# A change to a kernel

A Trainium2 kernel in raw Bass. Each change is traced through the code before it is run; then its result is given, and at the end why.

## The inputs

The reference program's inputs, by name, type and shape:

~~~text
x: float32 [3125, 128]
src: int32 [53125]
dst: int32 [53125]
L0_gnn_W: float32 [128, 128]
L0_gnn_b: float32 [128]
L0_gnn_gamma: float32 [128]
L0_gnn_beta: float32 [128]
L1_gnn_gcn_w: float32 [128, 128]
L1_gnn_gcn_b: float32 [128]
L1_gnn_gat_w: float32 [128, 256]
L1_gnn_att_src: float32 [2, 128]
L1_gnn_att_dst: float32 [2, 128]
L1_gnn_gat_b: float32 [128]
L1_gnn_ln_gamma: float32 [128]
L1_gnn_ln_beta: float32 [128]
L2_gnn_W: float32 [5, 256, 256]
L2_gnn_w_ih: float32 [768, 256]
L2_gnn_w_hh: float32 [768, 256]
L2_gnn_b_ih: float32 [768]
L2_gnn_b_hh: float32 [768]
L2_gnn_l0_w: float32 [256, 384]
L2_gnn_l0_b: float32 [256]
L2_gnn_l1_w: float32 [128, 256]
L2_gnn_l1_b: float32 [128]
L3_gnn_W_map: float32 [128, 128]
L3_gnn_b_map: float32 [128]
L3_gnn_W1: float32 [128, 64]
L3_gnn_att_src1: float32 [8, 8]
L3_gnn_att_dst1: float32 [8, 8]
L3_gnn_b1: float32 [64]
L3_gnn_W2: float32 [64, 128]
L3_gnn_att_src2: float32 [1, 128]
L3_gnn_att_dst2: float32 [1, 128]
L3_gnn_b2: float32 [128]
~~~

## The kernel

This version passes the check below. Parts that the changes do not touch are left out, as marked.

~~~python
from contextlib import ExitStack
import numpy as np
import concourse.bass as bass
from concourse import mybir
F32 = mybir.dt.float32
BF16 = mybir.dt.bfloat16
I32 = mybir.dt.int32
F16 = mybir.dt.float16
ALU = mybir.AluOpType
ACT = mybir.ActivationFunctionType
AX = mybir.AxisListType
P = 128
N = 3125
E = 53125
D = 128
NT = -(-N // P)
NP = NT * P
# ... lines 18 to 21 left out
ER = ET * P // EPR
ETR = EPR // P
REAL = ET + NT - 1
KJ = 8
KP = 59
STEPS = KP * KJ
HEADS = 8
ROWS = 64 + HEADS
SUMS = ROWS + HEADS + 1
EG = 11
BIG = 1e30
NEG = 0.2
EPS = 1e-5
S2 = 256
LAYERS = 5
W = 16
NW = 196
ND = NW * W
ROW = NT * W
SE = 256
NS = ET * P // SE
# ... lines 43 to 45 left out
BP = BK * BJ
# ... lines 47 to 49 left out
SRING = 8
CRING = 6
DG = 5
WORD = 4096
MC = 448
NMC = ND // MC
GT = 3
NGC = 8
# ... lines 58 to 64 left out
        self.fetched = nc.alloc_semaphore(name + "_fetched")
# ... lines 66 to 68 left out
        self.floor = None
    def together(self):
        return _Together(self)
# ... lines 72 to 75 left out
    def op(self, engine, build):
        self._queue(engine, build, 0)
    def dma(self, engine, out, in_):
        self._queue(engine, lambda e: e.dma_start(out, in_), 1)
# ... lines 80 to 83 left out
    def run(self, *lanes):
        chains = (self,) + lanes
        queues = {k: sorted(((at, n, need, build, kind) for n, c in enumerate(chains)
                             for at, need, build, kind in c.queues[k]), key=lambda q: q[:2]) for k in "ptvas"}
        for c in chains:
            c.queues, c.queued = {k: [] for k in "ptvas"}, 0
        def wait(e, c, need, seen):
            for sem, n, was in zip((c.done, c.landed, c.fetched), need, seen):
                if n > was:
                    e.wait_ge(sem, n)
            return tuple(map(max, need, seen))
        def emit(e, queue):
            seen = [(0, 0, 0)] * len(chains)
            for _, n, need, build, kind in queue:
                c = chains[n]
                seen[n] = wait(e, c, need, seen[n])
                build(e).then_inc((c.done, c.landed, c.fetched)[kind], 16 if kind else 1)
        with self.nc.Block() as block:
            @block.gpsimd
            def _(e):
                emit(e, queues["p"])
            @block.tensor
            def _(e):
                emit(e, queues["t"])
            @block.vector
            def _(e):
                emit(e, queues["v"])
            @block.scalar
            def _(e):
                emit(e, queues["a"])
            @block.sync
            def _(e):
                emit(e, queues["s"])
                for c in chains:
                    wait(e, c, c.counts, (0, 0, 0))
# ... lines 119 to 122 left out
        self.chain.floor = self.chain.counts
    def __exit__(self, *_):
        self.chain.floor = None
def node_rows(dram):
    return dram.rearrange("(t p) w -> p t w", p=P)
def grid(ap, at, rows, width, pitch=EPR):
    return bass.AP(ap.tensor, ap.offset + at, [[pitch, rows], [1, width]])
def half_way(lo, hi):
    return lo + 4 * ((hi - lo + 4) // 8)
def over_nodes(ap, nt=NT):
    return ap.unsqueeze(1).to_broadcast([ap.shape[0], nt, ap.shape[1]])
def over_features(ap, w):
    return ap.unsqueeze(2).to_broadcast([ap.shape[0], ap.shape[1], w])
class EdgeTables:
    def __init__(self, k, st, ps):
        nc = k.nc
        self.k, self.ps = k, ps
        sb = lambda name, shape, dt=F32: k.sb("tables_" + name, shape, dt, st)
        self.si, self.di = sb("src", [ER, EPR], I32), sb("dst", [ER, EPR + 2], I32)
        self.pack = sb("pack", [ER, ETR, 4, P])
        self.first, self.first_f = sb("first", [ER, ETR], I32), sb("first_f", [ER, ETR])
# ... lines 144 to 149 left out
        self.win_r = sb("win_r", [1, STEPS])
        self.rows = sb("rows", [P, KJ, 4 * P])
        self.place_r, self.valid_r, self.start_r, self.last_r = (sb(w, [KP, KJ, P]) for w in (
            "place_r", "valid_r", "start_r", "last_r"))
# ... lines 154 to 162 stand in the diff
        e.iota(self.step_row[:], [[1, STEPS]], base=0, channel_multiplier=0, **small)
        e.iota(self.step_c[:], [[KP, KJ]], base=0, channel_multiplier=1, **small).then_inc(self.drawn, 1)
        e.wait_ge(self.made, 7)
        e.wait_ge(self.stored, 16)
        for j in range(KJ):
# ... lines 168 to 174 stand in the diff
        e.dma_start(self.di[:, 1:rest + 1], grid(dst, 0, ER, rest)).then_inc(self.loaded, 16)
        e.dma_start(self.di[0:whole, rest + 1:EPR + 1], grid(dst, rest, whole, EPR - rest)).then_inc(self.loaded, 16)
        e.dma_start(self.si[:, 0:rest], grid(src, 0, ER, rest)).then_inc(self.loaded, 16)
# ... lines 178 to 190 stand in the diff
        e.memset(self.di[:], NP)
        e.memset(self.tile_i[:], 0)
        e.memset(self.si[:], 0).then_inc(made, 1)
        e.memset(self.one[:], 1.0)
        e.wait_ge(self.loaded, 6 * 16)
# ... lines 196 to 210 left out
        e.wait_ge(self.counted, 1)
        e.tensor_scalar(self.tile_i[0:KP, :], ps[0:KP, 7, 480:480 + KJ], -1.0, None, ALU.add).then_inc(made, 1)
        e.tensor_scalar(self.tile_c[:], ps[0:KP, 7, 480:480 + KJ], -1.0, None, ALU.add)
# ... lines 214 to 222 stand in the diff
            inst = e.tensor_scalar(self.place_r[:, j, :], self.rows[0:KP, j, P:2 * P], self.win128[:, j:j + 1], None, ALU.subtract)
        e.tensor_tensor(self.bf[:], part(1), self.win128[:].unsqueeze(2).to_broadcast([KP, KJ, P]), ALU.subtract).then_inc(made, 1)
        e.wait_ge(made, 11)
        e.tensor_scalar(self.valid_r[:], self.place_r[:], 0.0, None, ALU.is_ge).then_inc(made, 1)
# ... lines 227 to 236 left out
        e.tensor_reduce(self.any_f[:, 1, :], k.cut_last[:], AX.X, ALU.min).then_inc(made, 1)
        e.wait_ge(made, 16)
        e.tensor_copy(self.any8[:], self.any_f[:].unsqueeze(3).to_broadcast([KP, 2, KJ, 8])).then_inc(made, 1)
    def vector_steps(self, e):
        k, ps = self.k, self.ps
# ... lines 242 to 257 stand in the diff
        for g in range(ETR):
            e.matmul(ps[0:1, 7, 0:STEPS], self.one[0:ER, :], self.reached[:, g, :], start=g == 0, stop=g == ETR - 1)
# ... lines 260 to 264 left out
    def tensor_turn(self, e):
        ps, ident = self.ps, self.k.ident
# ... lines 267 to 275 left out
class Kernel:
    def __init__(self, nc, ins, out):
        self.nc, self.ins, self.out = nc, ins, out
        self.stack = ExitStack()
# ... lines 280 to 283 left out
    def sb(self, what, shape, dt=F32, stack=None, side=None):
        return (stack or self.stack).enter_context(self.nc.sbuf_tensor(self.name(what), shape, dt, side=side))
    def far(self, what, shape, dt=F32, stack=None):
        return self.sb(what, shape, dt, stack, "right")
    def dram(self, what, shape, dt=F32):
        return self.nc.dram_tensor(self.name(what), shape, dt, kind="Internal").ap()
    def psum(self, stack, shape=(P, 8, 512)):
        return stack.enter_context(self.nc.psum_tensor(self.name("psum"), list(shape), F32))
    def constants(self):
        sb = self.sb
        self.ident = sb("ident", [P, P])
        self.iota = sb("iota", [P, P])
        self.pidx = sb("pidx", [P, 1])
        self.ones = sb("ones", [P, P])
# ... lines 298 to 303 left out
        self.lanes = ((Chain(self.nc, "low"), 0, SPLIT), (Chain(self.nc, "high"), SPLIT, NT))
# ... lines 305 to 313 left out
        with c.together():
            c.op("p", lambda e: e.affine_select(out=self.ident[:], in_=self.ident[:], compare_op=ALU.not_equal,
# ... lines 316 to 330 stand in the diff
        st = ExitStack()
        keyt, lowt = self.sb("keyt", [P, 2, BP], F32, st), self.sb("lowt", [P, 2, BP], F32, st)
# ... lines 333 to 335 left out
        tile_i, before = self.sb("node_tile", [P, NT], I32, st), self.sb("node_before", [P, NT], F32, st)
# ... lines 337 to 339 left out
        ps = self.psum(st)
# ... lines 341 to 343 left out
        folded = self.sb("folded", [P, 2, 2, 3 * S2], F32, st)
        fold_loaded = nc.alloc_semaphore("fold_loaded")
# ... lines 346 to 351 left out
    def adjacency_tables(self, ps, keyt, lowt, keep_r, dest_r, seam_r, iota_hot, iota_low, nodes, norm, fold):
        nc = self.nc
        st = ExitStack()
        sb = lambda *a: self.sb(*a, stack=st)
        src, dst = self.ins["src"], self.ins["dst"]
        whole, rest = E // EPR, E % EPR
        table = self.dram("edge_pairs", [NS, SE], I32)
        si, di = sb("src_i", [ER, EPR], I32), sb("dst_i", [ER, EPR], I32)
        pack, dst_f = sb("pairs", [ER, EPR], I32), sb("dst_f", [ER, EPR])
        first, first_f = sb("first", [ER, 2], I32), sb("first_f", [ER, 2])
# ... lines 362 to 368 left out
        win_r, final, dest = sb("win_r", [1, BP]), sb("final", [1, BP]), sb("dest", [1, BP])
# ... lines 370 to 373 left out
        (loaded, stored, fetched, counted, made, turned, taken) = (nc.alloc_semaphore("pairs_" + n) for n in (
            "loaded", "stored", "fetched", "counted", "made", "turned", "taken"))
        drawn, nodes_in = nc.alloc_semaphore("pairs_drawn"), nc.alloc_semaphore("nodes_in")
        node, node_tile, before, dst_rows = nodes
# ... lines 378 to 383 left out
        stats, both = sb("first_stats", [P, NT, 6]), sb("first_both", [P, NT, 2])
        numbered, spread, compared, tiled, normed, rooted, listed = (nc.alloc_semaphore("nodes_" + n) for n in (
            "numbered", "spread", "compared", "tiled", "normed", "rooted", "listed"))
        flat = ps[:].rearrange("p b n -> p (b n)")
# ... lines 388 to 545 left out
        st = ExitStack()
# ... lines 547 to 551 left out
        hots, made, evicted, again, mended = (nc.alloc_semaphore("counts_" + n) for n in (
            "hots", "made", "evicted", "again", "mended"))
        stored = [nc.alloc_semaphore(f"counts_stored{s}") for s in range(SRING)]
# ... lines 555 to 557 left out
        node, node_tile, before, dst_rows = nodes
# ... lines 559 to 561 left out
        until, after = self.sb("node_until", [P, NT], F32, st), self.sb("node_after", [P, NT], F32, st)
        step_on = self.sb("node_step_on", [P, 2, P], F32, st)
        brought, under, summed, ended, moved, degree = (nc.alloc_semaphore("degree_" + n) for n in (
            "brought", "under", "summed", "ended", "moved", "degree"))
        parts = NT // DG
        wih, wl, folded, fold_loaded = fold
        folds, kept = nc.alloc_semaphore("fold_made"), nc.alloc_semaphore("fold_kept")
# ... lines 569 to 713 left out
        st = ExitStack()
        parts = self.sb("gcn_parts", [P, NT, 3, D], BF16, st)
        cols = self.sb("gcn_adj", [P, 2, MC // W, ROW], F16, st)
        sums = self.sb("gcn_sums", [P, 2, MC], F32, st)
        grp = 5
        near, far, agg, summed, turned, added, ended = (nc.alloc_semaphore(self.name("gcn_" + n)) for n in (
            "near", "far", "agg", "summed", "turned", "added", "ended"))
        loaded = [nc.alloc_semaphore(self.name(f"gcn_loaded{s}")) for s in range(2)]
# ... lines 722 to 766 left out
                def turn(c):
                    e.wait_ge(summed, c + 1)
                    if c >= 2:
                        e.wait_ge(added, c - 1)
                    for q, (t, p) in enumerate(tiles[c]):
                        mm = e.transpose(ps[0:p, 2 + c % 2, q * P:(q + 1) * P], sums[:, c % 2, q * P:q * P + p], self.ident[:])
                    mm.then_inc(turned, 1)
# ... lines 774 to 789 left out
    def run_lanes(self, *others):
        (low, _, _), (high, _, _) = self.lanes
        low.run(high, *others)
    def to_features(self, ps, h, ht, width=D):
        flat = ps[:].rearrange("p b n -> p (b n)")
        for c, lo, hi in self.lanes:
            def turn(e, lo=lo, hi=hi):
                for t in range(lo, hi):
                    last = e.transpose(flat[0:width, t * P:(t + 1) * P], h[:, t, :], self.ident[:])
                return last
            c.op("t", turn)
            mid = half_way(lo, hi)
            with c.together():
                for engine, t0, t1 in (("v", lo, mid), ("a", mid, hi)):
                    at = slice(t0 * P, t1 * P)
                    c.op(engine, lambda e, engine=engine, at=at:
                         (e.copy if engine == "a" else e.tensor_copy)(ht[0:width, at], flat[0:width, at]))
    def layer_norm(self, st, x, d, gamma=None, beta=None):
        stats = self.sb("stats", [P, NT, 6], F32, st)
        both = self.sb("mean_var", [P, NT, 2], F32, st)
        scale, shift = self.sb("scale", [P, NT], F32, st), self.sb("shift", [P, NT], F32, st)
        for c, lo, hi in self.lanes:
# ... lines 812 to 839 left out
    def row(self, name, st, parts=P):
        v = self.ins[name]
        if len(v.shape) == 2:
            v = v.rearrange("h c -> (h c)")
        t = self.sb(name, [parts, v.shape[0]], F32, st)
        self.c.dma("s", t[:], v.partition_broadcast(parts))
        return t
    def columns(self, name, st):
        v = self.ins[name]
        t = self.sb(name, [P, v.shape[0] // P], F32, st)
        for j in range(v.shape[0] // P):
            self.c.dma("s", t[:, j:j + 1], v[j * P:(j + 1) * P].rearrange("(p a) -> p a", a=1))
        return t
    def matrix(self, name, st):
        v = self.ins[name]
        k, w = v.shape
        if k <= P:
            t = self.sb(name, [k, w], F32, st)
            self.c.dma("s", t[:], v)
        else:
            t = self.sb(name, [P, k // P, w], F32, st)
            for j in range(k // P):
                self.c.dma("s", t[:, j, :], v[j * P:(j + 1) * P, :])
        return t
    def gcn(self, h, weight, bias, out):
        c = self.c
        st = ExitStack()
        ps = self.psum(st)
# ... lines 868 to 870 left out
        inner = ExitStack()
        own = self.sb("own", [P, NT, D], F32, st)
        ht = self.sb("ht", [P, NP], F32, inner)
        c.run()
        self.to_features(ps, h, ht)
        flat = ps[:].rearrange("p b n -> p (b n)")[:, 0:NP].rearrange("p (t w) -> p t w", w=D)
        for lane, lo, hi in self.lanes:
# ... lines 878 to 889 left out
    def attention_weights(self, st, weight, att_src, att_dst, heads, per):
        c = self.c
        kdim = self.ins[weight].shape[0]
        w = self.sb("w", [kdim, heads * per], F32, st)
        both = self.sb("att", [kdim, 2, heads * per], F32, st)
        prod = self.sb("prod", [kdim, 2, heads, per], F32, st)
        wa = self.sb("wa", [kdim, 2, heads], F32, st)
        def queue():
            with c.together():
                c.dma("s", w[:], self.ins[weight])
                for n, a in enumerate((att_src, att_dst)):
                    c.dma("s", both[:, n, :], self.ins[a].rearrange("h c -> (h c)").partition_broadcast(kdim))
            with c.together():
                for n in range(2):
                    c.op("v", lambda e, n=n: e.tensor_tensor(prod[:, n, :, :].rearrange("p h c -> p (h c)"), w[:],
# ... lines 905 to 980 stand in the diff
            at = slice(lo, hi)
            lane.op("v", lambda e, at=at: e.reciprocal(recip[:, at, :], hx[:, at, 64:72]))
            lane.op("v", lambda e, at=at: e.tensor_tensor(
                heads[:, at], heads[:, at],
# ... lines 985 to 993 stand in the diff
        place = self.sb("edge_place", [P, 2, EG * P], BF16, st)
# ... lines 995 to 1011 left out
        placed, fetched = ([nc.alloc_semaphore(f"edge_{n}{b}") for b in range(2)] for n in ("placed", "fetched"))
        flat = ps[:].rearrange("p b n -> p (b n)")
# ... lines 1014 to 1025 left out
        with nc.Block() as block:
# ... lines 1027 to 1044 left out
            def _(e):
# ... lines 1046 to 1069 left out
                def join_sums(c):
# ... lines 1071 to 1076 left out
                    e.tensor_tensor(part[:, :, 64:72], part[:, :, 64:72], ease[:, 1], ALU.mult).then_inc(joined, 1)
                    e.wait_ge(joined, 2 * c + 1)
# ... lines 1079 to 1084 stand in the diff
                        compare(g)
                        if g > (due[c - 1] if c else 0):
# ... lines 1087 to 1150 left out
            def _(e):
# ... lines 1152 to 1176 left out
                e.wait_ge(rising, KJ)
                e.activation(ease, fall[:], ACT.Exp).then_inc(eased, 1)
            @block.tensor
            def _(e):
                out_regs = [e.alloc_register(self.name("edge_out_reg")) for _ in range(4)]
# ... lines 1182 to 1187 stand in the diff
                        e.wait_ge(hots_t, g + 1)
                        if g >= 2:
                            e.wait_ge(added, g - 1)
                        for s in range(EG):
                            k = g * EG + s
                            if k % 4 == 0:
                                e.load(tab_regs, tab_r[0:1, k:k + 4])
                                of = [e.snap(r, min_val=0, max_val=3 * HEADS * (NT - 1)) for r in tab_regs]
# ... lines 1196 to 1224 left out
                    for s in range(n):
# ... lines 1226 to 1229 left out
                        mm = e.matmul(flat[:, bass.ds(to[k % 4], SUMS)], hot[:, s, :], rows[:, c % 2, s, :], start=False,
                                      stop=False, skip_group_check=True)
# ... lines 1232 to 1237 stand in the diff
        st = ExitStack()
        w, wa, _ = weights
        kdim = w.shape[0]
# ... lines 1241 to 1247 left out
        ps = self.psum(st)
        inner = ExitStack()
# ... lines 1250 to 1252 left out
        flat = ps[:].rearrange("p b n -> p (b n)")
# ... lines 1254 to 1256 left out
        for lane, lo, hi in self.lanes:
# ... lines 1258 to 1309 left out
        st = ExitStack()
        count = [3, 3, 3, 4, 4, 4, 4]
        first = [sum(count[:u]) for u in range(len(count))]
# ... lines 1313 to 1315 left out
        wide, nt = 4 * P, 4
# ... lines 1317 to 1321 left out
        cols = self.sb("gat_adj", [P, ring, wide // W, ROW], F16, st)
        acc = self.sb("gat_acc", [P, 2, 2, wide], F32, st)
# ... lines 1324 to 1328 left out
        high = self.sb("gat_high", [P, heads, nt], F32, st)
# ... lines 1330 to 1337 left out
        most, turned, small, spread, rowed, widened, copied, primed, relus, lowered, exps, weighed, summed, inverse, kept, own, ready = (
            nc.alloc_semaphore(self.name("gat_" + n)) for n in names)
        loaded = [nc.alloc_semaphore(self.name(f"gat_loaded{b}")) for b in range(ring)]
        also = nc.alloc_semaphore(self.name("gat_also")) if load else None
        dst = node_a[:, :, 1, :].rearrange("p t h -> p h t")
# ... lines 1343 to 1532 left out
                def turn(u, h):
                    e.wait_ge(most, (u + 1) * ends)
                    if u and h == 0:
                        e.wait_ge(rowed, u)
                    if h:
                        e.wait_ge(small, items * u + h)
                    for i, (t, p) in enumerate(tiles[u]):
                        mm = e.transpose(ps[0:p, 7, i * P:(i + 1) * P], acc[:, u % 2, h, i * P:i * P + p], self.ident[:])
                    mm.then_inc(turned, 1)
# ... lines 1542 to 1595 left out
        st = ExitStack()
        ps = self.psum(st)
# ... lines 1598 to 1631 left out
        st = ExitStack()
        with c.together():
            g, b, bias = (self.row("L1_gnn_" + n, st) for n in ("ln_gamma", "ln_beta", "gat_b"))
        ht = self.sb("ht1", [P, NP], F32, st)
# ... lines 1636 to 1638 left out
        weights = self.attention_weights(st, "L1_gnn_gat_w", "L1_gnn_att_src", "L1_gnn_att_dst", 2, D)
# ... lines 1640 to 1671 left out
    def gated_layer(self):
        nc, c = self.nc, self.c
        st = ExitStack()
# ... lines 1675 to 1680 stand in the diff
        cols = self.sb("gate_adj", [P, 2, MC // W, ROW], F16, loop)
        folded = self.sb("folded", [P, 2, 3 * S2], F32, loop)
        work = self.sb("gate_work", [P, 8 * MC], F32, loop)
        h = work[:, 0:NP].rearrange("p (t w) -> p t w", w=D)
        ps = self.psum(loop)
        flat = ps[:].rearrange("p b n -> p (b n)")
        first = ExitStack()
# ... lines 1688 to 1697 left out
        for lane, lo, hi in self.lanes:
            at, live = slice(lo, hi), slice(lo * P, min(hi * P, ND))
            def turn(e, lo=lo, hi=hi):
                for t in range(lo, hi):
                    last = e.transpose(flat[:, t * P:(t + 1) * P], h[:, t, :], self.ident[:])
                return last
# ... lines 1704 to 1712 left out
            lane.op("a", lambda e, at=at: e.copy(parts[0][:, at, 1, 0, :], h[:, at, :]))
            lane.op("v", lambda e, at=at: e.tensor_tensor(parts[0][:, at, 2, 0, :], h[:, at, :], parts[0][:, at, 1, 0, :],
# ... lines 1715 to 1737 stand in the diff
        added = nc.alloc_semaphore("mlp_added")
        edges = EdgeTables(self, mlp, ps)
        with nc.Block() as block:
            @block.gpsimd
            def _(e):
# ... lines 1743 to 1754 stand in the diff
                        for j, src in enumerate(sources):
# ... lines 1756 to 1765 stand in the diff
            def _(e):
                for n, (w, m, sources, out, bias) in enumerate(stages):
                    for q in range(NMC):
                        e.wait_ge(made, n * NMC + q + 1)
                        e.activation(out[:, q * MC:(q + 1) * MC], ps[:, q, 0:MC], ACT.Relu, bias=bias).then_inc(taken, 1)
# ... lines 1771 to 1777 stand in the diff
                                           ALU.add)
                inst.then_inc(added, 1)
# ... lines 1780 to 1786 stand in the diff
        whh, bih, bhh = self.whh, self.bih, self.bhh
        rz = work[:, 0:4 * most].rearrange("p (f g n) -> p f g n", f=2, g=2)
        n = work[:, 4 * most:6 * most].rearrange("p (f n) -> p f n", f=2)
        d = work[:, 6 * most:8 * most].rearrange("p (f n) -> p f n", f=2)
        flat_x = self.x[:].rearrange("p t w -> p (t w)")
        sums = flat_x[:, 0:4 * most].rearrange("p (b f n) -> p b f n", b=2, f=2)
        left = flat_x[:, 4 * most:4 * most + 1024].rearrange("p (b n) -> p b n", b=2)
        agg, summed, made, reset, update, tanhs, steps, turned, part, spare, weights = (
            nc.alloc_semaphore("gates_" + w) for w in (
                "agg", "summed", "made", "reset", "update", "tanh", "steps", "turned", "part", "left", "weights"))
        loaded = [nc.alloc_semaphore(f"gates_loaded{b}") for b in range(2)]
        last = LAYERS * NGC
# ... lines 1799 to 1810 left out
        with nc.Block() as block:
            @block.sync
            def _(e):
                for i in range(2, last):
                    lo, hi = span(i)
                    e.wait_ge(agg, i - 1)
                    e.dma_start(cols[:, i % 2, 0:(hi - lo) // W, :], self.adj[:, lo // W:hi // W, :]).then_inc(loaded[i % 2], 16)
# ... lines 1818 to 1823 stand in the diff
                    two = tiles(i)
                    for b, own in enumerate((two[0:2], two[2:])):
                        e.wait_ge(steps, 10 * i + 10)
                        if i:
                            e.wait_ge(spare, 4 * (i - 1) + b + 1)
                        for q, (t, p) in enumerate(own):
                            for f in range(2):
                                mm = e.transpose(ps[0:p, 6 + b, (2 * q + f) * P:(2 * q + f + 1) * P],
                                                 state[:, f, t * P:t * P + p], self.ident[:])
                        mm.then_inc(turned, 1)
# ... lines 1834 to 1995 left out
        st.close()
# ... lines 1997 to 2030 stand in the diff
            for lane, lo, hi in self.lanes:
                at = slice(lo, hi)
# ... lines 2033 to 2036 left out
                    lane.op("v", lambda e, at=at: e.tensor_scalar(g[:, at, :], g[:, at, :], 0.0, -1.0, ALU.max, ALU.add))
# ... lines 2038 to 2044 stand in the diff
        turn.close()
        def finish(v):
            for lane, lo, hi in self.lanes:
# ... lines 2048 to 2050 left out
                rows = slice(lo * P, min(hi, NT - 1) * P)
                lane.dma("s", node_rows(self.out[rows, :]), self.x[:, lo:min(hi, NT - 1), :])
# ... lines 2053 to 2059 stand in the diff
    with k.stack:
        k.constants()
# ... lines 2062 to 2084 left out
~~~

## The check

Each version is built for the chip and then run in the instruction-level simulator with its race detector on. The run must end, and the outputs must be finite and agree with the reference within bounds. A version can fail by a data race, a semaphore race, a deadlock, NaN or inf, wrong values, a read of memory that it has not written, or a refusal by the build. The simulator fills memory that was never written with NaN and refuses most reads of bytes that still belong to an earlier tile.

## Change 1, to the kernel above

~~~diff
--- before.py
+++ after.py
@@ -154,9 +154,12 @@
         self.bf = sb("bf", [KP, KJ, P], BF16)
         self.any_f = sb("any_f", [KP, 2, KJ])
         self.any8 = sb("any8", [KP, 2, KJ, 8])
-        self.drawn, self.loaded, self.made, self.stored, self.counted, self.fetched, self.kept, self.turned, self.taken = (
+        self.add_f, self.over = sb("add_f", [1, STEPS]), sb("over", [1, 4, STEPS])
+        self.tail = sb("tail", [P, 1])
+        (self.drawn, self.loaded, self.made, self.stored, self.counted, self.fetched, self.kept, self.turned, self.taken,
+         self.placed, self.ended) = (
             nc.alloc_semaphore("tables_" + n) for n in (
-                "drawn", "loaded", "made", "stored", "counted", "fetched", "kept", "turned", "taken"))
+                "drawn", "loaded", "made", "stored", "counted", "fetched", "kept", "turned", "taken", "placed", "ended"))
     def gpsimd(self, e):
         small = dict(allow_small_or_imprecise_dtypes=True)
         e.iota(self.tile_no[:], [[1, ETR]], base=0, channel_multiplier=ETR, **small)
@@ -168,7 +171,7 @@
             e.indirect_dma_start(out=self.rows[:, j, :], out_offset=None, in_=self.k.edge_scratch,
                                  in_offset=bass.IndirectOffsetOnAxis(ap=self.tile_i[:, j:j + 1], axis=0)
                                  ).then_inc(self.fetched, 16)
-    def sync(self, e):
+    def sync_loads(self, e):
         src, dst = self.k.ins["src"], self.k.ins["dst"]
         whole, rest = E // EPR, E % EPR
         e.wait_ge(self.made, 1)
@@ -178,13 +181,14 @@
         e.dma_start(self.si[0:whole, rest:EPR], grid(src, rest, whole, EPR - rest)).then_inc(self.loaded, 16)
         e.dma_start(self.di[1:ER, 0:1], grid(dst, EPR - 1, whole, 1), allow_slow_non_contiguous=True).then_inc(self.loaded, 16)
         e.dma_start(self.di[0:whole, EPR + 1:EPR + 2], grid(dst, EPR, whole, 1), allow_slow_non_contiguous=True).then_inc(self.loaded, 16)
+    def sync_stores(self, e):
         e.wait_ge(self.made, 2)
         e.dma_start(self.k.edge_scratch.rearrange("(p g) w -> p (g w)", g=ETR),
                     self.pack[:].rearrange("p g c q -> p (g c q)")).then_inc(self.stored, 16)
         e.wait_ge(self.made, 11)
         e.dma_start(self.k.row_scratch.rearrange("(j p q) -> p j q", j=KJ, p=KP), self.bf[:]).then_inc(self.kept, 16)
         e.wait_ge(self.kept, 16)
-    def vector_rows(self, e):
+    def vector_rows(self, e, weights):
         k, ps, made = self.k, self.ps, self.made
         row = lambda t, at: t[:, at:at + EPR].rearrange("p (g q) -> p g q", g=ETR)
         part = lambda n: self.rows[0:KP, :, n * P:(n + 1) * P]
@@ -214,9 +218,21 @@
         e.scalar_tensor_tensor(self.win_r[:], ps[0:1, 7, 0:STEPS], -1.0, self.step_row[0:1, :], ALU.mult, ALU.add).then_inc(made, 1)
         e.wait_ge(made, 8)
         e.tensor_tensor(self.win_c[:], self.step_c[:], self.tile_c[:], ALU.subtract)
-        e.tensor_scalar(k.window[:, 1:STEPS + 1], self.win_r[:], 1.0, None, ALU.add).then_inc(made, 1)
+        e.tensor_scalar(self.add_f[:], self.win_r[:], float(SUMS), float(SUMS), ALU.mult, ALU.add)
+        e.tensor_scalar(k.tab_r[:], self.win_r[:], 3.0 * HEADS, 3.0 * HEADS, ALU.mult, ALU.add).then_inc(made, 1)
         e.wait_ge(made, 9)
         e.tensor_scalar(self.win128[:], self.win_c[:], float(P), None, ALU.mult).then_inc(made, 1)
+        for b in range(4):
+            inst = e.tensor_scalar(self.over[:, b, :], self.win_r[:], 6.0 * (b + 1) - 1.0, 512.0 - 6 * SUMS, ALU.is_ge, ALU.mult)
+        inst.then_inc(self.placed, 1)
+        e.wait_ge(self.placed, 1)
+        e.tensor_tensor(self.over[:, 0:2, :], self.over[:, 0:2, :], self.over[:, 2:4, :], ALU.add).then_inc(self.placed, 1)
+        e.tensor_scalar(self.tail[:], k.pidx[:], P - 1.0, None, ALU.is_equal)
+        e.wait_ge(self.placed, 2)
+        e.tensor_tensor(self.add_f[:], self.add_f[:], self.over[:, 0, :], ALU.add).then_inc(self.placed, 1)
+        e.wait_ge(self.placed, 3)
+        e.tensor_tensor(k.out_r[:], self.add_f[:], self.over[:, 1, :], ALU.add)
+        weights(e)
         e.wait_ge(made, 10)
         e.wait_ge(self.fetched, 16 * KJ)
         for j in range(KJ):
@@ -242,16 +258,21 @@
         e.wait_ge(self.turned, 1)
         e.tensor_copy(k.src_idx[:], ps[:, 0, 0:STEPS])
         e.wait_ge(self.turned, 3)
-        e.tensor_copy(k.valid[:], ps[:, 2, 0:STEPS])
+        e.tensor_copy(k.valid[:], ps[:, 2, 0:STEPS]).then_inc(self.ended, 1)
         e.wait_ge(self.turned, 5)
         e.tensor_copy(k.rows_start[:], ps[0:8, 4, 0:STEPS])
         e.tensor_copy(k.rows_last[:], ps[0:8, 5, 0:STEPS])
+        e.wait_ge(self.ended, 1)
+        e.tensor_scalar(k.floor[:], k.valid[:], -1.0, BIG, ALU.add, ALU.mult)
+        e.wait_ge(self.taken, 1)
+        at = slice(KP - 1, (KJ - 1) * KP, KP)
+        e.scalar_tensor_tensor(k.last[:, at], k.valid[:, at], self.tail[:, 0:1], k.last[:, at], ALU.mult, ALU.max)
     def scalar_steps(self, e):
         k, ps = self.k, self.ps
         e.wait_ge(self.turned, 2)
-        e.copy(k.place[:], ps[:, 1, 0:STEPS])
+        e.mul(k.minus[:], ps[:, 1, 0:STEPS], -1.0)
         e.wait_ge(self.turned, 4)
-        e.copy(k.last[:], ps[:, 3, 0:STEPS])
+        e.copy(k.last[:], ps[:, 3, 0:STEPS]).then_inc(self.taken, 1)
     def tensor_count(self, e):
         ps = self.ps
         e.wait_ge(self.made, 6)
@@ -316,15 +337,21 @@
                                                 fill=1.0, base=0, pattern=[[-1, P]], channel_multiplier=1))
             c.op("v", lambda e: e.memset(self.live[0:LAST, :], 1.0))
     def edge_places(self):
-        self.src_idx = self.far("src_idx", [P, STEPS], I32)
-        self.place = self.far("place", [P, STEPS])
-        self.window = self.far("window", [1, STEPS + 4], I32)
-        self.valid = self.far("valid", [P, STEPS])
-        self.last = self.far("last", [P, STEPS])
-        self.cut_start = self.far("cut_start", [KP, KJ, P])
-        self.cut_last = self.far("cut_last", [KP, KJ, P])
-        self.rows_start = self.far("rows_start", [8, STEPS])
-        self.rows_last = self.far("rows_last", [8, STEPS])
+        self.row_2 = self.far("b2", [P, D])
+        self.w2, self.wa2 = self.far("w2", [64, D]), self.far("wa2", [64, 2, 1])
+        self.edge_stack = ExitStack()
+        far = lambda *a: self.far(*a, stack=self.edge_stack)
+        self.row_1 = far("b1", [P, 64])
+        self.fold_1, self.fold_b = far("fold_1", [P, ROWS + HEADS]), far("fold_b", [P, ROWS + HEADS])
+        self.out_r, self.tab_r = far("edge_out_r", [1, STEPS], I32), far("edge_tab_r", [1, STEPS], I32)
+        self.floor, self.minus = far("edge_floor", [P, STEPS]), far("edge_minus", [P, STEPS])
+        self.src_idx = far("src_idx", [P, STEPS], I32)
+        self.valid = far("valid", [P, STEPS])
+        self.last = far("last", [P, STEPS])
+        self.cut_start = far("cut_start", [KP, KJ, P])
+        self.cut_last = far("cut_last", [KP, KJ, P])
+        self.rows_start = far("rows_start", [8, STEPS])
+        self.rows_last = far("rows_last", [8, STEPS])
     def adjacency(self, h):
         nc = self.nc
         self.adj = self.dram("adj", [P, NW + SPARE, ROW], F16)
@@ -905,76 +932,38 @@
                                                              both[:, n, :], ALU.mult))
             c.op("v", lambda e: e.tensor_reduce(wa[:], prod[:], AX.X, ALU.add))
         return w, wa, queue
-    def edge_attend(self, ht, weights, finish):
+    def edge_attend(self, finish):
         c = self.c
         st = ExitStack()
-        w, wa, _ = weights
-        kdim = w.shape[0]
         table = self.dram("edge_table", [NP, ROWS])
         hx = self.sb("edge_hx", [P, NT, ROWS], F32, st)
         ad = self.sb("edge_ad", [P, NT, HEADS], F32, st)
         high = self.sb("edge_high", [P, 2, NT, HEADS], F32, st)
         tab = self.sb("edge_tab", [P, NT, 3, HEADS], BF16, st)
-        out_r, tab_r = self.sb("edge_out_r", [1, STEPS], I32, st), self.sb("edge_tab_r", [1, STEPS], I32, st)
-        floor, minus = self.sb("edge_floor", [P, STEPS], F32, st), self.sb("edge_minus", [P, STEPS], F32, st)
         ps = self.psum(st)
         inner = ExitStack()
-        both = self.sb("edge_w", [kdim, ROWS + HEADS], F32, inner)
-        win_f, add_f = self.sb("edge_win_f", [1, STEPS], F32, inner), self.sb("edge_add_f", [1, STEPS], F32, inner)
-        over = self.sb("edge_over", [1, 4, STEPS], F32, inner)
-        tail = self.sb("edge_tail", [P, 1], F32, inner)
+        h, first = self.sb("h3", [P, NT, D], F32, inner), self.sb("first3", [P, NP], F32, inner)
         flat = ps[:].rearrange("p b n -> p (b n)")
-        with c.together():
-            c.op("v", lambda e: e.tensor_copy(both[:, 0:64], w[:]))
-            c.op("v", lambda e: e.tensor_copy(both[:, 64:80], wa[:].rearrange("p a h -> p (a h)")))
-            c.op("v", lambda e: e.tensor_scalar(floor[:], self.valid[:], -1.0, BIG, ALU.add, ALU.mult))
-            c.op("v", lambda e: e.tensor_scalar(minus[:], self.place[:], -1.0, None, ALU.mult))
-            c.op("v", lambda e: e.tensor_copy(win_f[:], self.window[:, 1:STEPS + 1]))
-            c.op("v", lambda e: e.tensor_scalar(tail[:], self.pidx[:], P - 1.0, None, ALU.is_equal))
-        c.run()
-        with c.together():
-            c.op("v", lambda e: e.tensor_scalar(tab_r[:], win_f[:], 3.0 * HEADS, None, ALU.mult))
-            c.op("v", lambda e: e.tensor_scalar(add_f[:], win_f[:], float(SUMS), None, ALU.mult))
-            for b in range(4):
-                c.op("v", lambda e, b=b: e.tensor_scalar(over[:, b, :], win_f[:], 6.0 * (b + 1), 512.0 - 6 * SUMS,
-                                                         ALU.is_ge, ALU.mult))
-            for j in range(1, KJ):
-                at = slice(j * KP - 1, j * KP)
-                c.op("v", lambda e, at=at: e.scalar_tensor_tensor(self.last[:, at], self.valid[:, at], tail[:, 0:1],
-                                                                  self.last[:, at], ALU.mult, ALU.max))
-        with c.together():
-            c.op("v", lambda e: e.tensor_tensor(over[:, 0:2, :], over[:, 0:2, :], over[:, 2:4, :], ALU.add))
-        c.op("v", lambda e: e.tensor_tensor(over[:, 0, :], over[:, 0, :], over[:, 1, :], ALU.add))
-        c.op("v", lambda e: e.tensor_tensor(out_r[:], add_f[:], over[:, 0, :], ALU.add))
+        self.layer_norm(inner, self.x[:], h[:])
+        self.to_features(ps, h, first)
         for lane, lo, hi in self.lanes:
             at = slice(lo, hi)
             def product(e, lo=lo, hi=hi):
                 for t in range(lo, hi):
-                    last = e.matmul(flat[:, t * P:t * P + ROWS + HEADS], ht[0:kdim, t * P:(t + 1) * P], both[:],
+                    last = e.matmul(flat[:, t * P:t * P + ROWS + HEADS], first[:, t * P:(t + 1) * P], self.fold_1[:],
                                     start=True, stop=True)
                 return last
             lane.op("t", product)
+            wide = flat[:, lo * P:hi * P].rearrange("p (t w) -> p t w", w=P)
             with lane.together():
-                for engine, t0, t1 in (("v", lo, half_way(lo, hi)), ("a", half_way(lo, hi), hi)):
-                    wide = flat[:, t0 * P:t1 * P].rearrange("p (t w) -> p t w", w=P)
-                    copy = lambda e, *of, engine=engine: (e.copy if engine == "a" else e.tensor_copy)(*of)
-                    lane.op(engine, lambda e, t0=t0, t1=t1, wide=wide, copy=copy: copy(e, hx[:, t0:t1, :], wide[:, :, 0:ROWS]))
-                    lane.op(engine, lambda e, t0=t0, t1=t1, wide=wide, copy=copy: copy(e, ad[:, t0:t1, :], wide[:, :, ROWS:ROWS + HEADS]))
-            with lane.together():
-                lane.dma("s", node_rows(table[lo * P:hi * P, :]), hx[:, at, :])
-                lane.op("v", lambda e, at=at: e.tensor_tensor(high[:, 0, at, :], ad[:, at, :], hx[:, at, 64:72], ALU.add))
-            with lane.together():
-                lane.op("v", lambda e, at=at: e.scalar_tensor_tensor(high[:, 0, at, :], high[:, 0, at, :], NEG,
-                                                                     high[:, 0, at, :], ALU.mult, ALU.max))
-                lane.op("v", lambda e, at=at: e.memset(hx[:, at, 64:72], 1.0))
-            for n in range(3):
-                lane.op("v", lambda e, at=at, n=n: e.tensor_copy(tab[:, at, n, :], ad[:, at, :]))
-                if n < 2:
-                    lane.op("v", lambda e, at=at, n=n: e.tensor_tensor(ad[:, at, :], ad[:, at, :], tab[:, at, n, :],
-                                                                       ALU.subtract))
+                lane.op("v", lambda e, at=at, wide=wide: e.tensor_tensor(
+                    hx[:, at, :], wide[:, :, 0:ROWS], over_nodes(self.fold_b[:, 0:ROWS], at.stop - at.start), ALU.add))
+                lane.op("v", lambda e, at=at, wide=wide: e.tensor_tensor(
+                    ad[:, at, :], wide[:, :, ROWS:ROWS + HEADS], over_nodes(self.fold_b[:, ROWS:ROWS + HEADS], at.stop - at.start), ALU.add))
+            lane.dma("s", node_rows(table[lo * P:hi * P, :]), hx[:, at, :])
         self.run_lanes(c)
         inner.close()
-        self.edge_chunks(ps, table, hx, high, tab, floor, minus, out_r, tab_r)
+        self.edge_chunks(ps, table, hx, ad, high, tab)
         recip = self.sb("edge_recip", [P, NT, HEADS], F32, st)
         heads = hx[:, :, 0:64].rearrange("p t (h c) -> p t h c", h=HEADS)
         for lane, lo, hi in self.lanes:
@@ -985,9 +974,11 @@
                 recip[:, at, :].unsqueeze(3).to_broadcast([P, at.stop - at.start, HEADS, 8]), ALU.mult))
         finish(hx[:, :, 0:64])
         st.close()
-    def edge_chunks(self, ps, table, acc, high, tab, floor, minus, out_r, tab_r):
+    def edge_chunks(self, ps, table, acc, ad, high, tab):
         nc = self.nc
         st = ExitStack()
+        floor, minus, out_r, tab_r = self.floor, self.minus, self.out_r, self.tab_r
+        begun = nc.alloc_semaphore("edge_begun")
         rows = self.sb("edge_rows", [P, 2, KP, SUMS], F32, st)
         hot = self.sb("edge_hot", [P, KP, P], F32, st)
         on_dst = self.sb("edge_on_dst", [P, REAL, HEADS], F32, st)
@@ -1079,6 +1070,19 @@
                     e.tensor_tensor(acc[:], acc[:], part[:, :, 0:72], ALU.add).then_inc(joined, 1)
                 e.memset(carry[:], -BIG)
                 e.memset(zero[:], 0.0).then_inc(zeroed, 1)
+                e.tensor_copy(tab[:, :, 0, :], ad[:])
+                e.tensor_tensor(high[:, 0], ad[:], acc[:, :, 64:72], ALU.add).then_inc(begun, 1)
+                e.wait_ge(begun, 1)
+                e.memset(acc[:, :, 64:72], 1.0)
+                e.scalar_tensor_tensor(high[:, 0], high[:, 0], NEG, high[:, 0], ALU.mult, ALU.max)
+                e.tensor_tensor(ad[:], ad[:], tab[:, :, 0, :], ALU.subtract).then_inc(begun, 1)
+                e.wait_ge(begun, 2)
+                e.tensor_copy(tab[:, :, 1, :], ad[:]).then_inc(begun, 1)
+                e.wait_ge(begun, 3)
+                e.tensor_tensor(ad[:], ad[:], tab[:, :, 1, :], ALU.subtract).then_inc(begun, 1)
+                e.wait_ge(begun, 4)
+                e.tensor_copy(tab[:, :, 2, :], ad[:]).then_inc(begun, 1)
+                e.wait_ge(begun, 5)
                 for c in range(KJ):
                     b, n = c % 2, size[c]
                     for g in range(due[c - 1] if c else 0, due[c]):
@@ -1182,6 +1186,7 @@
                 tab_regs = [e.alloc_register(self.name("edge_tab_reg")) for _ in range(4)]
                 flat_tab = tab[:].rearrange("p t n h -> p (t n h)")
                 e.wait_ge(zeroed, 1)
+                e.wait_ge(begun, 5)
                 for c in range(KJ):
                     n = size[c]
                     for g in range(due[c - 1] if c else 0, due[c]):
@@ -1232,6 +1237,10 @@
                     mm.then_inc(summed, 1)
                 for r in out_regs + tab_regs:
                     e.free_register(r)
+        nc.clear_and_free_semaphores([
+            hots_t, products, added, masks, logits, lines, first, ends_up, ends_in, carries, carries_up, carries_in, second,
+            peaks, peaks_up, tops, falls, weights, filled, marks, scaled, offs, hots, zeroed, summed, taken, present, larger,
+            rising, eased, joined, begun] + placed + fetched)
         st.close()
     def dense_attend(self, ht, weights, heads, finish, load=None):
         c = self.c
@@ -1675,6 +1684,19 @@
         state = self.sb("state", [P, 2, ND], F32, st)
         flat_x = self.x[:].rearrange("p t w -> p (t w)")
         away = self.dram("away", [2, P, NP])
+        l0, l1 = self.sb("l0", [P, 3, S2], F32, st), self.sb("l1", [P, 2, D], F32, st)
+        b0, b1 = self.sb("l0_b", [P, 2], F32, st), self.sb("l1_b", [P, 1], F32, st)
+        x1t = self.sb("x1t", [P, NP], F32, st)
+        ahead = nc.alloc_semaphore("dense_ahead")
+        def load_dense(e):
+            ins = self.ins
+            for t, w in ((l0, ins["L2_gnn_l0_w"]), (l1, ins["L2_gnn_l1_w"])):
+                for j in range(w.shape[0] // P):
+                    e.dma_start(t[:, j, :], w[j * P:(j + 1) * P, :]).then_inc(ahead, 16)
+            for t, v in ((b0, ins["L2_gnn_l0_b"]), (b1, ins["L2_gnn_l1_b"])):
+                for j in range(v.shape[0] // P):
+                    e.dma_start(t[:, j:j + 1], v[j * P:(j + 1) * P].rearrange("(p a) -> p a", a=1)).then_inc(ahead, 16)
+            e.dma_start(x1t[:, 0:ND], away[1, :, 0:ND]).then_inc(ahead, 16)
         loop = ExitStack()
         brz = self.sb("brz", [P, 6], F32, loop)
         parts = [self.sb(f"parts{b}", [P, NT, 3, 2, P], BF16, loop) for b in range(2)]
@@ -1715,23 +1737,40 @@
                                                           ALU.subtract))
         self.run_lanes(c)
         first.close()
-        self.gated_steps(ps, state, parts, brz, cols, folded, work)
+        self.gated_steps(ps, state, parts, brz, cols, folded, work, load_dense)
         loop.close()
         self.gated_stack.close()
         self.edge_places()
         mlp = ExitStack()
         ps = self.psum(mlp)
-        with c.together():
-            l0, l1 = self.matrix("L2_gnn_l0_w", mlp), self.matrix("L2_gnn_l1_w", mlp)
-            b0, b1 = self.columns("L2_gnn_l0_b", mlp), self.columns("L2_gnn_l1_b", mlp)
-            x1t = self.sb("x1t", [P, NP], F32, mlp)
-            c.dma("s", flat_x, away[0, :, :])
-            c.dma("a", x1t[:, 0:ND], away[1, :, 0:ND])
-            c.op("v", lambda e: e.memset(self.window[:], 0))
-        c.run()
         y1 = self.sb("y1", [P, 2, ND], F32, mlp)
         y2 = self.sb("y2", [P, ND], F32, mlp)
-        made, taken, turned = (nc.alloc_semaphore("mlp_" + n) for n in ("made", "taken", "turned"))
+        made, taken, turned, x_in, rest, given, gave, folds, got = (nc.alloc_semaphore("mlp_" + n) for n in (
+            "made", "taken", "turned", "x_in", "rest", "given", "gave", "folds", "got"))
+        ins = self.ins
+        wm, bm = self.sb("w_map", [P, P], F32, mlp), self.sb("b_map", [P, 1], F32, mlp)
+        w1, att1, prod1 = (self.sb(n, [P, k, 64], F32, mlp) for n, k in (("w1", 1), ("att1", 2), ("prod1", 2)))
+        both, wide_b = self.sb("w1_wa", [P, ROWS + HEADS], F32, mlp), self.sb("wide_b_map", [P, P], F32, mlp)
+        wm_t = self.sb("w_map_t", [P, P], F32, mlp)
+        att2, prod2 = self.sb("att2", [64, 2, D], F32, mlp), self.sb("prod2", [64, 2, D], F32, mlp)
+        line = lambda v: v.rearrange("h c -> (h c)") if len(v.shape) == 2 else v
+        def weights(e):
+            e.wait_ge(rest, 16 * 10)
+            e.tensor_copy(both[:, 0:64], w1[:, 0, :])
+            e.tensor_scalar(wide_b[:], self.ones[:], bm[:, 0:1], None, ALU.mult)
+            for n in range(2):
+                e.tensor_tensor(prod1[:, n, :], w1[:, 0, :], att1[:, n, :], ALU.mult)
+                inst = e.tensor_tensor(prod2[:, n, :], self.w2[:], att2[:, n, :], ALU.mult)
+            inst.then_inc(given, 1)
+            e.wait_ge(given, 1)
+            e.tensor_reduce(both[:, 64:80].rearrange("p (a h) -> p a h", a=2),
+                            prod1[:].rearrange("p a (h c) -> p a h c", h=HEADS), AX.X, ALU.add)
+            e.tensor_reduce(self.wa2[:], prod2[:].unsqueeze(2), AX.X, ALU.add).then_inc(given, 1)
+            e.wait_ge(folds, 1)
+            e.tensor_copy(wm_t[:], ps[:, 7, 0:P]).then_inc(got, 1)
+            e.wait_ge(folds, 2)
+            e.tensor_copy(self.fold_1[:], ps[:, 7, P:P + ROWS + HEADS])
+            e.tensor_copy(self.fold_b[:], ps[:, 7, 256:256 + ROWS + HEADS])
         stages = [(l0, m, (state[:, 0, :], state[:, 1, :], x1t[:]), y1[:, m, :], b0[:, m:m + 1]) for m in range(2)]
         stages.append((l1, 0, (y1[:, 0, :], y1[:, 1, :]), y2[:], b1[:, 0:1]))
         flat = ps[:].rearrange("p b n -> p (b n)")
@@ -1743,12 +1782,34 @@
                 edges.gpsimd(e)
             @block.sync
             def _(e):
-                edges.sync(e)
+                edges.sync_loads(e)
+                for t, v in ((wm[:], ins["L3_gnn_W_map"]), (w1[:, 0, :], ins["L3_gnn_W1"]), (self.w2[:], ins["L3_gnn_W2"]),
+                             (bm[:], ins["L3_gnn_b_map"].rearrange("(p a) -> p a", a=1))):
+                    e.dma_start(t, v).then_inc(rest, 16)
+                for t, n in ((att1, 1), (att2, 2)):
+                    for j, way in enumerate(("src", "dst")):
+                        e.dma_start(t[:, j, :], line(ins[f"L3_gnn_att_{way}{n}"]).partition_broadcast(t.shape[0])).then_inc(rest, 16)
+                for t, v in ((self.row_1, ins["L3_gnn_b1"]), (self.row_2, ins["L3_gnn_b2"])):
+                    e.dma_start(t[:], line(v).partition_broadcast(P)).then_inc(rest, 16)
+                e.dma_start(flat_x, away[0, :, :]).then_inc(x_in, 16)
+                edges.sync_stores(e)
             @block.tensor
             def _(e):
+                def turn(q):
+                    e.wait_ge(taken, 2 * NMC + q + 1)
+                    for t in range(q * MC // P, NT if q == NMC - 1 else (q + 1) * MC // P):
+                        p = min(P, ND - t * P)
+                        e.transpose(flat[0:p, t * P:(t + 1) * P], y2[:, t * P:t * P + p], self.ident[:]).then_inc(turned, 1)
+                e.wait_ge(ahead, 16 * 9)
                 for n, (w, m, sources, out, bias) in enumerate(stages):
                     if n == 1:
                         edges.tensor_count(e)
+                    if n == 2:
+                        e.wait_ge(given, 2)
+                        e.transpose(ps[:, 7, 0:P], wm[:], self.ident[:]).then_inc(folds, 1)
+                        e.matmul(ps[:, 7, 256:256 + ROWS + HEADS], wide_b[:], both[:], start=True, stop=True)
+                        e.wait_ge(got, 1)
+                        e.matmul(ps[:, 7, P:P + ROWS + HEADS], wm_t[:], both[:], start=True, stop=True).then_inc(folds, 1)
                     for q in range(NMC):
                         if n:
                             e.wait_ge(taken, (n - 1) * NMC + q + 1)
@@ -1756,10 +1817,9 @@
                             mm = e.matmul(ps[:, q, 0:MC], w[:, j, m * P:(m + 1) * P], src[:, q * MC:(q + 1) * MC],
                                           start=j == 0, stop=j == len(sources) - 1)
                         mm.then_inc(made, 1)
-                e.wait_ge(taken, 3 * NMC)
-                for t in range(NT):
-                    p = min(P, ND - t * P)
-                    e.transpose(flat[0:p, t * P:(t + 1) * P], y2[:, t * P:t * P + p], self.ident[:]).then_inc(turned, 1)
+                        if n == 2 and q:
+                            turn(q - 1)
+                turn(NMC - 1)
                 e.wait_ge(added, 1)
                 edges.tensor_turn(e)
             @block.scalar
@@ -1771,7 +1831,8 @@
                 edges.scalar_steps(e)
             @block.vector
             def _(e):
-                edges.vector_rows(e)
+                edges.vector_rows(e, weights)
+                e.wait_ge(x_in, 16)
                 for t0, t1, p in ((0, 8, P), (8, 16, P), (16, NT - 1, P), (NT - 1, NT, ND - (NT - 1) * P)):
                     e.wait_ge(turned, t1)
                     inst = e.tensor_tensor(flat_x[0:p, t0 * P:t1 * P], flat_x[0:p, t0 * P:t1 * P], flat[0:p, t0 * P:t1 * P],
@@ -1780,7 +1841,7 @@
                 edges.vector_steps(e)
         mlp.close()
         st.close()
-    def gated_steps(self, ps, state, parts, brz, cols, folded, work):
+    def gated_steps(self, ps, state, parts, brz, cols, folded, work, load_dense):
         nc = self.nc
         st = ExitStack()
         most = max(min(GT * P * (c + 1), ND) - GT * P * c if c < NGC - 1 else ND - GT * P * c for c in range(NGC))
@@ -1818,6 +1879,8 @@
                     if i % NGC == 0:
                         e.wait_ge(made, 8 * i)
                         e.dma_start(folded[:].rearrange("p m w -> p (m w)"), self.folded_rows[i // NGC]).then_inc(weights, 16)
+                    if i == last - NGC + 2:
+                        load_dense(e)
             @block.tensor
             def _(e):
                 def turn(i):
@@ -1997,34 +2060,9 @@
     def gat_gat_layer(self):
         c = self.c
         st = ExitStack()
-        with c.together():
-            b1, b2 = self.row("L3_gnn_b1", st), self.row("L3_gnn_b2", st)
+        b1, b2 = self.row_1, self.row_2
         g = self.sb("g3", [P, NT, 64], F32, st)
         ht = self.sb("ht3", [P, NP], F32, st)
-        weights_1 = self.attention_weights(st, "L3_gnn_W1", "L3_gnn_att_src1", "L3_gnn_att_dst1", 8, 8)
-        weights_2 = self.attention_weights(st, "L3_gnn_W2", "L3_gnn_att_src2", "L3_gnn_att_dst2", 1, D)
-        inner = ExitStack()
-        h = self.sb("h3", [P, NT, D], F32, inner)
-        first = self.sb("first3", [P, NP], F32, inner)
-        with c.together():
-            wm, bm = self.matrix("L3_gnn_W_map", inner), self.columns("L3_gnn_b_map", inner)
-        c.run()
-        self.layer_norm(inner, self.x[:], h[:])
-        ps = self.psum(inner)
-        self.to_features(ps, h, first)
-        flat = ps[:].rearrange("p b n -> p (b n)")
-        for lane, lo, hi in self.lanes:
-            def mapped(e, lo=lo, hi=hi):
-                for a in range(lo * P, hi * P, 512):
-                    b = min(a + 512, hi * P)
-                    last = e.matmul(flat[:, a:b], wm[:], first[:, a:b], start=True, stop=True)
-                return last
-            lane.op("t", mapped)
-            lane.op("a", lambda e, cols=slice(lo * P, hi * P): e.activation(ht[:, cols], flat[:, cols], ACT.Identity, bias=bm[:, 0:1]))
-        weights_1[2]()
-        weights_2[2]()
-        self.run_lanes(c)
-        inner.close()
         def elu(heads):
             last = ExitStack()
             low = self.sb("low", [P, NT, 64], F32, last)
@@ -2038,7 +2076,8 @@
                 lane.op("v", lambda e, at=at: e.tensor_tensor(g[:, at, :], g[:, at, :], low[:, at, :], ALU.add))
             self.run_lanes()
             last.close()
-        self.edge_attend(ht, weights_1, elu)
+        self.edge_attend(elu)
+        self.edge_stack.close()
         turn = ExitStack()
         self.to_features(self.psum(turn), g, ht, 64)
         self.run_lanes()
@@ -2053,7 +2092,7 @@
                 if hi == NT:
                     lane.dma("s", self.out[(NT - 1) * P:N, :], self.x[0:LAST, NT - 1, :])
             self.run_lanes()
-        self.dense_attend(ht, weights_2, 1, finish)
+        self.dense_attend(ht, (self.w2, self.wa2, None), 1, finish)
         st.close()
 def build(nc, ins, out):
     k = Kernel(nc, ins, out)
~~~

### Trace

1. The hunks in order.
 - `EdgeTables.__init__`: adds `add_f`, `over`, `tail` and the semaphores `placed`, `ended`.
 - `sync` is split into `sync_loads` and `sync_stores`.
 - `vector_rows` now builds `k.tab_r` and `k.out_r` and calls `weights(e)`.
 - `vector_steps` and `scalar_steps`: `minus`, `floor` and the `last` fix move here, on `ended` and `taken`.
 - `edge_places`: new `far` buffers, most under `edge_stack`.
 - `edge_attend`: one product with `fold_1`, bias `fold_b`, no map through PSUM.
 - `edge_chunks`: `high`, `tab` and the ones column move into the block on `begun`; semaphores are freed at the end.
 - `gated_layer`: `l0`, `l1`, `b0`, `b1`, `x1t` move to `st`, loaded on `ahead` at i == last - NGC + 2.
 - The mlp block: loads on `rest` and `x_in`, folds in PSUM bank 7 on `given`, `folds`, `got`, and transposes interleaved with stage 2.
 - `gat_gat_layer`: the map is removed.

2. Prefetch. NW = 196, ND = 3136, MC = 448, NMC = 7, NT = 25, last = 40. The sync loop runs i = 2..39, and 40 - 8 + 2 = 34 is met once. `load_dense` issues 3 + 2 + 2 + 1 + 1 = 9 DMAs, and `e.wait_ge(ahead, 16 * 9)` asks for all nine. `x1t` receives columns 0..3135; the last source slice is 2688:3136. No unwritten column is read. The loop-time growth is about 17 KiB; the buffers of `gated_stack` are left out, so the total cannot be formed.

3. Load counts in the mlp block. `rest` gets 4 + 4 + 2 = 10 increments of 16, and `weights` waits `16 * 10`. `x_in` gets one, and the vector engine waits 16 before touching `flat_x`. Does a cycle form? Tensor at n == 2 waits `given` 2. Vector needs `counted`, which tensor issues at n == 1, and `rest`, which sync issues after `made` 1 and before its wait on `made` 2. `weights` stands before the waits on `made` 10 and `fetched`, and needs only `folds` from tensor. `e.wait_ge(got, 1)` is met by the copy that needs only `folds` 1. No cycle in the printed lines.

4. The window arithmetic. Old `window` held win_r + 1. `tab_r` is win_r * 24 + 24, `add_f` is win_r * SUMS + SUMS, and the threshold 6(b+1) on win_r + 1 becomes 6(b+1) - 1 on win_r. The values match. Same-engine reads: `over` is read after `placed` 1, its sum after `placed` 2, `add_f` after `placed` 2 and again after `placed` 3. The write of `add_f` precedes the `placed` increments on a strict FIFO engine. Closed.

5. Interleaved transposes. `turn(q - 1)` runs after stage 2's matmul q and waits `taken` 14 + q.
 - turn(0): t = 0..2, bank 0, `taken` 15.
 - turn(2), called at q = 3: t = 7..9, banks 1 and 2, `taken` 17, so stage-2 banks 0..2 are evacuated.
 - turn(6): t = 21..24, banks 5 and 6, `taken` 21.
 Could a transpose enter a bank that ScalarE still reads? Columns end at or below 448q, so the bank is at most q - 1, already taken. The sources `y2[:, t*P:t*P+p]` end within the same taken chunk. Vector waits `turned` 8, 16, 24, 25, which close banks 0-1, 2-3, 4-5, 6. No bank is shared at once here.

6. Fold algebra. `wm_t` holds wm transposed, so the third matmul gives wm @ both. `wide_b.T @ both` gives bm @ both on every row. `both` is complete: columns 0:64 by the copy, 64:80 by the reduce that raises `given` to 2. Values agree with map then W1.

7. Bank 7 order before the folds. Vector reads `ps[0:1, 7, 0:STEPS]` and `ps[0:KP, 7, 480:480 + KJ]` before `weights(e)`. Those reads finish before `given` reaches 2, since VectorE is FIFO. Tensor starts its transpose only after that. Closed for the entry.

8. Inside the folds. Tensor issues:
 `e.transpose(ps[:, 7, 0:P], wm[:], self.ident[:]).then_inc(folds, 1)`
 `e.matmul(ps[:, 7, 256:256 + ROWS + HEADS], wide_b[:], both[:], start=True, stop=True)`
 `e.wait_ge(got, 1)`.
 Vector does `e.wait_ge(folds, 1)` and then `e.tensor_copy(wm_t[:], ps[:, 7, 0:P]).then_inc(got, 1)`. Is the second matmul ordered with that copy? The copy starts once the transpose completes. The matmul stands before `wait_ge(got, 1)`, so it does not wait for the copy. It increments nothing before the copy, so the copy does not wait for it either. The bytes differ: columns 0:128 against 256:336. The bank is the same, bank 7, on all four quadrants. The Trainium skill's PSUM page says a TensorE write and a VectorE read in one bank and quadrant at once raise `PSUM_COLLISION`, even on disjoint columns, and advises guarding by bank. Nothing closes this.

9. Exit from the folds. Vector copies `fold_1` and `fold_b` after `folds` 2, raised by the last matmul, which follows the second in order. Tensor then uses banks 0..6. The third matmul waits for `got`, so it does not meet the first copy. Only the middle matmul is unguarded.

10. `vector_steps`. `slice(58, 413, 59)` names 58, 117, ..., 412: seven columns, the old j*KP - 1 for j = 1..7. `valid` is guarded by `ended` 1; ScalarE's `last` by `taken` 1. `tables_taken` existed before, and any other increment of it would be in lines left out.

11. `edge_chunks`. `begun` counts 1 (high), 2 (first subtract), 3 (tab 1), 4 (second subtract), 5 (tab 2). Each dependent read waits the previous count, and tensor waits 5 before using `tab`. The memset of `acc[:, :, 64:72]` follows `begun` 1, after `high` has read it, and after `run_lanes` has waited for the table DMA. Other readers of `high` are in lines left out. The freeing call stands after the block ends; how the block orders it is not printed.

12. Weighing. The one printed fault is step 8: TensorE's fold-bias matmul and VectorE's copy of the transposed map share bank 7 with no edge between them, on every run. A detector that works by bank reports it in the mlp block, ahead of anything in the edge layer. The remaining doubts (loop space, unseen uses of `taken`) rest on lines left out. The forecast is a PSUM bank conflict between the second fold matmul and `tensor_copy(wm_t[:], ...)`.

Verdict before the run: it fails with a data race (chance of passing: 25 in 100).

### Result

The version failed with a data race.

~~~text
PsumBankConflict: PSUM bank conflict (core 0): DVE READ(psum_231) and the earlier PE WRITE(psum_231) both use PSUM bank 7, partitions 0-31, and nothing orders them: the earlier instruction is PE instruction #11089 and engine DVE is only synchronized with PE instructions through #11088.
Prior Instruction I-30421 :  PE Matmult out=[dt.float32@psum_231_set+3840:[[4096, 128], [1, 80]]] in=[dt.float32@w1_wa_239_set:[[80, 128], [1, 80]], dt.float32@wide_b_map_240_set:[[128, 128], [1, 128]]] start_tensor_calc=True stop_tensor_calc=True tile_size=(128, 128) tile_position=(0, 0) 
Current Instruction I-30630 : DVE TensorCopy wait:S[mlp_folds]>=1 out=[dt.float32@w_map_t_241_set:[[128, 128], [1, 128]]] in=[dt.float32@psum_231_set+3584:[[4096, 128], [1, 128]]]  update:S[mlp_got]++1
~~~

## Trying a fix

Step 8 found it: PE #11089, the `wide_b` by `both` matmul, shares bank 7 with the `w_map_t` copy, which waits only for `mlp_folds` 1, raised by #11088. The repair must order that matmul with the copy; issued before the transpose, it is covered by that increment.

~~~diff
--- before.py
+++ after.py
@@ -1807,6 +1807,6 @@
                     if n == 2:
                         e.wait_ge(given, 2)
+                        e.matmul(ps[:, 7, 256:256 + ROWS + HEADS], wide_b[:], both[:], start=True, stop=True)
                         e.transpose(ps[:, 7, 0:P], wm[:], self.ident[:]).then_inc(folds, 1)
-                        e.matmul(ps[:, 7, 256:256 + ROWS + HEADS], wide_b[:], both[:], start=True, stop=True)
                         e.wait_ge(got, 1)
                         e.matmul(ps[:, 7, P:P + ROWS + HEADS], wm_t[:], both[:], start=True, stop=True).then_inc(folds, 1)
~~~

The transpose completes after the bias matmul, so `folds` 1 covers both, and the last matmul still waits for `got`. No count changes. Columns 256:336 keep their data: the transpose and the last matmul overwrite only columns 0:128 and 128:208, and nothing accumulates there. The remaining risk is a second fault behind the first, in the edge layer, parts of which are left out. A pass is more likely than not. Chance of passing: 77 in 100.

The patched version passed the check.

The run confirms that, with the bias matmul ahead of the transpose, the check reports no conflict and no second fault; the patched version was not run on a chip. The patch cures the fault and keeps every part of the change. The printed code also allows the bias matmul to stand after `e.wait_ge(got, 1)`.

## Why change 1 failed

The deciding rule is on the Trainium skill's PSUM page: two engines may not use one bank and quadrant at once, whatever the columns. An increment on one TensorE matmul or transpose covers that instruction and the earlier ones, not a later write to the same bank. No earlier guard was lost, because the folds in bank 7 are new with the change.

On a chip. A run would go wrong if the two overlap: that page reports `PSUM_COLLISION` and wrong data in the colliding read. How often this kernel would overlap them was not run.

The trace in hindsight. Step 8 decided it.

Step 5 is false in "Columns end at or below 448q" for turn(6), which is called after the loop and is q = 7 in that count: each transpose writes 128 flat PSUM columns, so it ends at column 3200, above 448 * 7 = 3136. With 512 columns to a bank it reaches bank 6, which is still q - 1. The conclusion holds, since turn(6) waits `taken` 21, which covers banks 0 to 6.

Step 6 is false in "64:80 by the reduce that raises `given` to 2": the reduce into `both[:, 64:80]` carries no increment, and the next one, into `self.wa2`, raises `given` to 2. The conclusion holds, since VectorE is strict FIFO and the reduce into `both` comes first.

The patched version settles the doubts on loop space and on other uses of `taken`, for the check. Steps 2, 10 and 11 leaned on left-out lines and said so.

To carry over. When a semaphore is raised on one of several TensorE instructions that write the same PSUM bank and quadrant, and the engine it releases accesses that bank and quadrant, check that this access is also ordered with the later writes there, even on disjoint columns.
